# Macaron block in raw Bass: slot schedule of the FFN router mask, and the cross-engine waits around the shared PSUM banks

A Trainium2 kernel in raw Bass, reviewed for correctness before it was run.

## The reference

~~~python
import numpy as np
import jax
import jax.numpy as jnp
def _softmax(x, axis=-1):
    return jax.nn.softmax(x, axis=axis)
def _gelu(x):
    return jax.nn.gelu(x, approximate=True)
def _silu(x):
    return jax.nn.silu(x)
def _sigmoid(x):
    return jax.nn.sigmoid(x)
def _layernorm(x, axis=-1, eps=1e-05):
    m = jnp.mean(x, axis=axis, keepdims=True)
    v = jnp.var(x, axis=axis, keepdims=True)
    return (x - m) / jnp.sqrt(v + eps)
def _scatter_add(tgt, idx, src, axis=0):
    return tgt.at[idx].add(src)
def _segment_sum(src, seg, n):
    return jax.ops.segment_sum(src, seg, n)
kernel_name = 'mk_macaron_d1_jaxref_r8_c2c39a'
def setup_inputs(seed: int=0):
    np.random.seed(seed)
    _w = jnp.asarray
    def _L0_attn_setup():
        import jax, jax.numpy as jnp
        import numpy as np
        from jax import lax
        D_MODEL, D_STATE, D_CONV, EXPAND = (128, 16, 4, 2)
        D_INNER = EXPAND * D_MODEL
        DT_RANK = (D_MODEL + 15) // 16
        B, T = (4, 256)
        def _causal_depthwise_conv(xb, conv_w, conv_b):
            inp = xb.transpose(0, 2, 1)
            ker = conv_w[:, None, :]
            dn = lax.conv_dimension_numbers(inp.shape, ker.shape, ('NCH', 'OIH', 'NCH'))
            out = lax.conv_general_dilated(inp, ker, window_strides=(1,), padding=[(D_CONV - 1, 0)], dimension_numbers=dn, feature_group_count=D_INNER)
            return (out + conv_b[None, :, None]).transpose(0, 2, 1)
        key = jax.random.key(seed)
        ks = jax.random.split(key, 10)
        s = lambda fan_in: 1.0 / np.sqrt(fan_in)
        return {'x': jax.random.normal(ks[0], (B, T, D_MODEL), dtype=jnp.float32), 'in_proj_w': jax.random.normal(ks[1], (D_MODEL, 2 * D_INNER), dtype=jnp.float32) * s(D_MODEL), 'conv_w': jax.random.normal(ks[2], (D_INNER, D_CONV), dtype=jnp.float32) * s(D_CONV), 'conv_b': jax.random.normal(ks[3], (D_INNER,), dtype=jnp.float32) * 0.1, 'x_proj_w': jax.random.normal(ks[4], (D_INNER, DT_RANK + 2 * D_STATE), dtype=jnp.float32) * s(D_INNER), 'dt_proj_w': jax.random.normal(ks[5], (DT_RANK, D_INNER), dtype=jnp.float32) * s(DT_RANK), 'dt_proj_b': jax.random.normal(ks[6], (D_INNER,), dtype=jnp.float32) * 0.1, 'A_log': jax.random.normal(ks[7], (D_INNER, D_STATE), dtype=jnp.float32) * 0.5, 'D_param': jnp.ones((D_INNER,), dtype=jnp.float32), 'out_proj_w': jax.random.normal(ks[8], (D_INNER, D_MODEL), dtype=jnp.float32) * s(D_INNER)}
    _L0_attn_in = _L0_attn_setup()
    def _L0_ffn_setup():
        import jax, jax.numpy as jnp
        import numpy as np
        B, S, D, E, K = (2, 256, 128, 8, 2)
        H = 4 * D
        key = jax.random.key(seed)
        ks = jax.random.split(key, 6)
        x = jax.random.normal(ks[0], (B, S, D), dtype=jnp.float32)
        lim_g = np.sqrt(6.0 / (D + E)).astype(np.float32)
        W_gate = jax.random.uniform(ks[1], (D, E), minval=-lim_g, maxval=lim_g, dtype=jnp.float32)
        lim1 = np.sqrt(1.0 / D).astype(np.float32)
        lim2 = np.sqrt(1.0 / H).astype(np.float32)
        W1 = jax.random.uniform(ks[2], (E, D, H), minval=-lim1, maxval=lim1, dtype=jnp.float32)
        b1 = jax.random.uniform(ks[3], (E, H), minval=-lim1, maxval=lim1, dtype=jnp.float32)
        W2 = jax.random.uniform(ks[4], (E, H, D), minval=-lim2, maxval=lim2, dtype=jnp.float32)
        b2 = jax.random.uniform(ks[5], (E, D), minval=-lim2, maxval=lim2, dtype=jnp.float32)
        return {'x': x, 'W_gate': W_gate, 'W1': W1, 'b1': b1, 'W2': W2, 'b2': b2}
    _L0_ffn_in = _L0_ffn_setup()
    _d = {'L0_attn_x': _L0_attn_in['x'], 'L0_attn_in_proj_w': _L0_attn_in['in_proj_w'], 'L0_attn_conv_w': _L0_attn_in['conv_w'], 'L0_attn_conv_b': _L0_attn_in['conv_b'], 'L0_attn_x_proj_w': _L0_attn_in['x_proj_w'], 'L0_attn_dt_proj_w': _L0_attn_in['dt_proj_w'], 'L0_attn_dt_proj_b': _L0_attn_in['dt_proj_b'], 'L0_attn_A_log': _L0_attn_in['A_log'], 'L0_attn_D_param': _L0_attn_in['D_param'], 'L0_attn_out_proj_w': _L0_attn_in['out_proj_w'], 'L0_ffn_W_gate': _L0_ffn_in['W_gate'], 'L0_ffn_W1': _L0_ffn_in['W1'], 'L0_ffn_b1': _L0_ffn_in['b1'], 'L0_ffn_W2': _L0_ffn_in['W2'], 'L0_ffn_b2': _L0_ffn_in['b2']}
    _x0 = _d['L0_attn_x']
    _d['L0_attn_x'] = jax.random.normal(jax.random.fold_in(jax.random.key(seed), 1), (4, 512, 128), dtype=_x0.dtype)
    del _x0
    return _d
def reference(L0_attn_x, L0_attn_in_proj_w, L0_attn_conv_w, L0_attn_conv_b, L0_attn_x_proj_w, L0_attn_dt_proj_w, L0_attn_dt_proj_b, L0_attn_A_log, L0_attn_D_param, L0_attn_out_proj_w, L0_ffn_W_gate, L0_ffn_W1, L0_ffn_b1, L0_ffn_W2, L0_ffn_b2):
    def _L0_attn_ref(x, in_proj_w, conv_w, conv_b, x_proj_w, dt_proj_w, dt_proj_b, A_log, D_param, out_proj_w):
        import jax, jax.numpy as jnp
        import numpy as np
        from jax import lax
        D_MODEL, D_STATE, D_CONV, EXPAND = (128, 16, 4, 2)
        D_INNER = EXPAND * D_MODEL
        DT_RANK = (D_MODEL + 15) // 16
        B, T = (4, 256)
        def _causal_depthwise_conv(xb, conv_w, conv_b):
            inp = xb.transpose(0, 2, 1)
            ker = conv_w[:, None, :]
            dn = lax.conv_dimension_numbers(inp.shape, ker.shape, ('NCH', 'OIH', 'NCH'))
            out = lax.conv_general_dilated(inp, ker, window_strides=(1,), padding=[(D_CONV - 1, 0)], dimension_numbers=dn, feature_group_count=D_INNER)
            return (out + conv_b[None, :, None]).transpose(0, 2, 1)
        xz = x @ in_proj_w
        xb, z = jnp.split(xz, 2, axis=-1)
        xb = jax.nn.silu(_causal_depthwise_conv(xb, conv_w, conv_b))
        proj = xb @ x_proj_w
        dt = jax.nn.softplus(proj[..., :DT_RANK] @ dt_proj_w + dt_proj_b)
        b = proj[..., DT_RANK:DT_RANK + D_STATE]
        c = proj[..., DT_RANK + D_STATE:]
        a = -jnp.exp(A_log)
        def step(state, ts):
            u_t, dt_t, b_t, c_t = ts
            da = jnp.exp(dt_t[:, :, None] * a)
            dbu = dt_t[:, :, None] * b_t[:, None, :] * u_t[:, :, None]
            state = da * state + dbu
            y_t = jnp.einsum('bds,bs->bd', state, c_t)
            return (state, y_t)
        state0 = jnp.zeros((x.shape[0], D_INNER, D_STATE), dtype=x.dtype)
        to_t = lambda v: jnp.swapaxes(v, 0, 1)
        _, ys = lax.scan(step, state0, (to_t(xb), to_t(dt), to_t(b), to_t(c)))
        y = jnp.swapaxes(ys, 0, 1)
        y = (y + D_param * xb) * jax.nn.silu(z)
        return y @ out_proj_w
    def _L0_ffn_ref(x, W_gate, W1, b1, W2, b2):
        import jax, jax.numpy as jnp
        import numpy as np
        B, S, D, E, K = (2, 256, 128, 8, 2)
        H = 4 * D
        gate = jnp.einsum('bsd,de->bse', x, W_gate)
        kth = jax.lax.top_k(gate, K)[0][..., -1:]
        mask = jax.nn.softmax(jnp.where(gate >= kth, gate, -jnp.inf), axis=-1)
        h = jax.nn.relu(jnp.einsum('bsd,edh->bseh', x, W1) + b1)
        y = jnp.einsum('bseh,ehd->bsed', h, W2) + b2
        return (y * mask[..., None]).mean(axis=-2)
    x = L0_attn_x
    x = x + 0.5 * _L0_ffn_ref(_layernorm(x, axis=-1), L0_ffn_W_gate, L0_ffn_W1, L0_ffn_b1, L0_ffn_W2, L0_ffn_b2)
    x = x + _L0_attn_ref(_layernorm(x, axis=-1), L0_attn_in_proj_w, L0_attn_conv_w, L0_attn_conv_b, L0_attn_x_proj_w, L0_attn_dt_proj_w, L0_attn_dt_proj_b, L0_attn_A_log, L0_attn_D_param, L0_attn_out_proj_w)
    x = x + 0.5 * _L0_ffn_ref(_layernorm(x, axis=-1), L0_ffn_W_gate, L0_ffn_W1, L0_ffn_b1, L0_ffn_W2, L0_ffn_b2)
    return x
_drawn_inputs = setup_inputs
def setup_inputs(seed=0):
    import zlib
    import numpy as np
    out = dict(_drawn_inputs(seed))
    spreads = {'L0_attn_D_param': (1.0, 0.2)}
    factors = {'L0_ffn_W_gate': 3.018, 'L0_ffn_W1': 3.243, 'L0_ffn_b1': 26.881, 'L0_ffn_b2': 8.0}
    for name, (base, spread) in spreads.items():
        noise = np.random.default_rng([zlib.crc32(name.encode()), seed]).standard_normal(out[name].shape)
        drawn = base * np.exp(spread * noise) if base else spread * noise
        out[name] = jnp.asarray(drawn.astype(out[name].dtype))
    for name, factor in factors.items():
        out[name] = (out[name] * factor).astype(out[name].dtype)
    return out
~~~

## The kernel before

This version failed with a data race:

~~~text
PsumBankConflict: PSUM bank conflict (core 0): Activation READ(fs_ps) and the earlier PE WRITE(fs_ps) both use PSUM bank 4, partitions 0-31, and nothing orders them: the earlier instruction is PE instruction #179 and engine Activation is only synchronized with PE instructions through #171. Two engines may not access one 2048-byte PSUM bank within the same 32-partition quadrant at the same time, reads included and whether or not their bytes overlap (here partitions 0-127 on PE and 0-7 on Activation): the bank is one single-ported RAM per partition and the hardware does not arbitrate. On trn2 the NEFF runs to completion and NRT reports TRAINIUM_NC_ERROR_TYPE_PSUM_COLLISION (NRT_EXEC_COMPLETED_WITH_ERR, code 1004), a colliding read can return corrupted data and a colliding Activation or DVE write is mostly dropped; measured for every pairing of a PE write, an Activation read or write and a DVE read or write in one block, clean across quadrants and across banks. Order the two with a semaphore wait, or put them on different banks. (neuron-cc's scheduler fences such pairs, in a pass concourse does not run; Tile serializes the accesses to each PSUM bank.)
Prior Instruction I-2066 :  PE Matmult out=[dt.float32@fs_ps_set+384:[[512, 128], [1, 128]]] in=[dt.float32@ident_set:[[128, 128], [1, 128]], dt.float32@y_sum_set+384:[[512, 128], [1, 128]]] start_tensor_calc=True stop_tensor_calc=True is_transpose=True tile_size=(128, 128) tile_position=(0, 0)  update:S[f_back]++1
[cut]
~~~

~~~python
from contextlib import ExitStack
import concourse.bass as bass
from concourse import mybir
def macaron_kernel(nc, x, in_proj_w, conv_w, conv_b, x_proj_w, dt_proj_w, dt_proj_b, A_log, D_param,
                   out_proj_w, W_gate, W1, b1, W2, b2, ident_in, out):
    f32, f32r = mybir.dt.float32, mybir.dt.float32r
    ALU, ACT, AX = mybir.AluOpType, mybir.ActivationFunctionType, mybir.AxisListType
    P = 128
    B, T, D = x.shape
    TT = T // P
    E, _, H = W1.shape
    HT = H // P
    UNITS = E * HT
    DI = conv_w.shape[0]
    NH = DI // P
    TAPS = conv_w.shape[1]
    S = A_log.shape[1]
    R = dt_proj_w.shape[0]
    EPS = 1e-5
    FFN_SCALE = 0.5 / E
    ctx = ExitStack()
    with ctx:
        def sb(name, shape, dt=f32):
            return ctx.enter_context(nc.sbuf_tensor(name, shape, dt))
        def sem(name):
            return ctx.enter_context(nc.semaphore(name))
        ident = sb("ident", [P, P])
        w1_hi = sb("w1_hi", [P, E, H], f32r)
        w1_lo = sb("w1_lo", [P, E, H], f32r)
        w2 = sb("w2", [P, E, HT, D])
        VECS = UNITS + 3 * NH
        vec_rows = sb("vec_rows", [VECS, P])
        vec_cols = sb("vec_cols", [P, VECS])
        b2_sb = sb("b2_sb", [E, D])
        w_gate = sb("w_gate", [P, E])
        in_hi = sb("in_hi", [P, 2 * DI], f32r)
        in_lo = sb("in_lo", [P, 2 * DI], f32r)
        conv_sb = sb("conv_sb", [P, NH, TAPS])
        conv_half = sb("conv_half", [P, NH, TAPS])
        convb_half = sb("convb_half", [P, NH])
        xproj_sb = sb("xproj_sb", [P, NH, 2 * S + R])
        dtw_sb = sb("dtw_sb", [2 * S + R, DI])
        alog_sb = sb("alog_sb", [P, NH, S])
        aexp_sb = sb("aexp_sb", [P, NH, S])
        a_neg = sb("a_neg", [P, NH, S])
        convb_sb, dtb_sb, dskip_sb = (vec_cols[:, UNITS + i * NH:UNITS + (i + 1) * NH] for i in range(3))
        outp_sb = sb("outp_sb", [P, NH, D])
        outp_half = sb("outp_half", [P, NH, D])
        spread = sb("spread", [4 * S, 2 * S, P], f32r)
        neg_half = sb("neg_half", [P, TT])
        unused = sb("unused", [P, 1])
        xres = sb("xres", [P, B, TT, D])
        f_stat = sb("f_stat", [P, TT, 6])
        f_mv = sb("f_mv", [P, TT, 2])
        f_var = sb("f_var", [P, TT])
        f_rstd = sb("f_rstd", [P, TT])
        f_norm = sb("f_norm", [P, TT, D])
        f_xT = sb("f_xT", [P, T])
        f_xhi = sb("f_xhi", [P, T], f32r)
        f_xlo = sb("f_xlo", [P, T], f32r)
        gate = sb("gate", [P, TT, E])
        top = sb("top", [P, TT, 8])
        gshift = sb("gshift", [P, TT, E])
        gkeep = sb("gkeep", [P, TT, E])
        gexp = sb("gexp", [P, TT, E])
        gsum = sb("gsum", [P, TT])
        grec = sb("grec", [P, TT])
        mask = sb("mask", [P, TT, E])
        maskT = sb("maskT", [E, T])
        mask_bc = sb("mask_bc", [P, E, T])
        NHB = 4
        hid = sb("hid", [P, NHB, T])
        y_part = sb("y_part", [P, 2, T])
        y_sum = sb("y_sum", [P, T])
        m_stat = sb("m_stat", [P, TT, 6])
        m_mv = sb("m_mv", [P, TT, 2])
        m_var = sb("m_var", [P, TT])
        m_rstd = sb("m_rstd", [P, TT])
        m_xhi = sb("m_xhi", [P, T], f32r)
        m_xlo = sb("m_xlo", [P, T], f32r)
        xpad = sb("xpad", [P, NH, TAPS - 1 + T])
        zg = sb("zg", [P, 2, NH, T])
        u = sb("u", [P, 2, NH, T])
        conv = sb("conv", [P, NH, T])
        conv_th = sb("conv_th", [P, NH, T])
        bc = sb("bc", [4 * S, T], f32r)
        dt_low = sb("dt_low", [2 * S + R, T])
        dt = sb("dt", [P, NH, T])
        dtu = sb("dtu", [P, NH, T])
        decay = sb("decay", [P, 2, NH, T])
        inject = sb("inject", [P, 2, NH, T])
        state = sb("state", [P, 2, NH, T])
        read = sb("read", [P, 2, NH, T])
        y_ssm = sb("y_ssm", [P, NH, T])
        z_th, dt_lin, dt_abs = conv_th, conv, conv_th
        w1_stage = [buf[:, i, :, :].rearrange("p h t -> p (h t)")[:, j * H:(j + 1) * H]
                    for buf in (decay, inject) for i in range(2) for j in range(NH * T // H)]
        in_stage = state[:, 0, 0, 0:2 * DI]
        m_norm = conv[:, :, :].rearrange("p h (q d) -> p (h q) d", d=D)
        mask_dram = nc.dram_tensor("mask_dram", (3, E, T), f32).ap()
        def pb(name):
            return ctx.enter_context(nc.psum_tensor(name, [P, T], f32))
        z_ps = [pb("z_ps0"), pb("z_ps1")]
        ye_ps = [pb("ye_ps0"), pb("ye_ps1")]
        fs_ps = pb("fs_ps")
        ms_ps = pb("ms_ps")
        b_ps = pb("b_ps")
        c_ps = pb("c_ps")
        ld_x = [sem(f"ld_x{b}") for b in range(B)]
        ld_w1 = [sem(f"ld_w1_{e}") for e in range(E)]
        ld_w2 = [sem(f"ld_w2_{i}") for i in range(4)]
        ld_small = sem("ld_small")
        ld_mix = sem("ld_mix")
        w1_hi_done = sem("w1_hi_done")
        w1_lo_done = sem("w1_lo_done")
        vec_turned = sem("vec_turned")
        vec_ready = sem("vec_ready")
        const_set = sem("const_set")
        spread_set = sem("spread_set")
        mix_prep = sem("mix_prep")
        mix_exp = sem("mix_exp")
        mix_split = sem("mix_split")
        x_written = sem("x_written")
        f_ln, f_pow = sem("f_ln"), sem("f_pow")
        f_turned, f_copied, f_hi, f_lo = sem("f_turned"), sem("f_copied"), sem("f_hi"), sem("f_lo")
        f_gated, f_route, f_exp = sem("f_gated"), sem("f_route"), sem("f_exp")
        f_bias = sem("f_bias")
        f_mturned, f_mcopied = sem("f_mturned"), sem("f_mcopied")
        mask_out, mask_in = sem("mask_out"), [sem(f"mask_in{c}") for c in range(E // 2)]
        f_up, f_relu, f_down = sem("f_up"), sem("f_relu"), sem("f_down")
        f_scaled, f_added, f_back = sem("f_scaled"), sem("f_added"), sem("f_back")
        m_ln, m_pow = sem("m_ln"), sem("m_pow")
        m_turned, m_hi, m_lo = sem("m_turned"), sem("m_hi"), sem("m_lo")
        m_inproj, m_evac, m_conv, m_tanh = sem("m_inproj"), sem("m_evac"), sem("m_conv"), sem("m_tanh")
        m_gz, m_u, m_xproj, m_bchi, m_bclo = sem("m_gz"), sem("m_u"), sem("m_xproj"), sem("m_bchi"), sem("m_bclo")
        m_dtproj, m_soft, m_dt, m_dtu = sem("m_dtproj"), sem("m_soft"), sem("m_dt"), sem("m_dtu")
        m_B, m_C, m_decay, m_inject = sem("m_B"), sem("m_C"), sem("m_decay"), sem("m_inject")
        m_scan, m_read, m_sum = sem("m_scan"), sem("m_read"), sem("m_sum")
        m_y, m_outproj = sem("m_y"), sem("m_outproj")
        stored = sem("stored")
        def pass_steps(n, own, following, last=False):
            steps = []
            for i in range(UNITS):
                steps.append(("F", i, n))
                if n > 0:
                    steps += [("F", name, n - 1) for name, at in END.items() if at == i]
                steps += [("F", name, n) for name, at in own.items() if at == i]
                steps += [("F", ("scale", e), n) for e in range(E - 1) if i == SCALE_AT(e)]
                steps += [("F", ("add", e), n) for e in range(1, E - 1) if i == SCALE_AT(e) + 1]
                steps += [("F", name, n + 1) for name, at in following.items() if at == i]
            steps.append(("F", "tail", n))
            steps += [("F", name, n) for name in END] if last else [("F", "split", n + 1)]
            return steps
        END = {("scale", E - 1): 1, ("add", E - 1): 2, "epi": 4}
        def SCALE_AT(e):
            return max(HT * e + HT + 2, HT + 5)
        EARLY_HEAD = dict(ln=8, turn=12, gate=14, route=15, mask=21, bias=23)
        LATE_MASK = dict(gate=0, route=0, mask=3, bias=4)
        FIRST = [("F", s, 0) for s in ("ln", "turn", "split")] + pass_steps(0, LATE_MASK, dict(ln=10, turn=14))
        LOOP_F = (pass_steps(1, LATE_MASK, EARLY_HEAD) + pass_steps(2, {}, dict(ln=26, turn=29))
                  + pass_steps(3, LATE_MASK, dict(ln=27, turn=30)))
        LAST = pass_steps(1, LATE_MASK, {}, last=True)
        M_PLAN = [(None, 5), ("ln", 0, 2.5), ("turn", 0, 1.5)]
        M_PLAN += [(("inproj", j), 0, 1) for j in range(2 * NH)] + [("conv", 0, 4), ("xproj", 0, 1),
                                                                    ("dtproj", 0, 1), ("soft", 0, 1)]
        EARLY = {S - 7: ["ln"], S - 6: ["turn"], S - 5: [("inproj", 0)], S - 4: [("inproj", 1)],
                 S - 3: [("inproj", 2)], S - 2: [("inproj", 3)], S - 1: ["conv"]}
        for st in range(S):
            M_PLAN += [(name, 1, 0) for name in EARLY.get(st, [])] + [(st, 0, 2.0)]
        M_PLAN += [("xproj", 1, 1), ("gather", 0, 1), ("dtproj", 1, 1), ("epi", 0, 1), ("soft", 1, 1)]
        M_PLAN += [(st, 1, 2.0) for st in range(S)] + [("gather", 1, 1), ("epi", 1, 0)]
        def weave():
            steps, at, units = [], 0, 0
            for name, *place in M_PLAN:
                if name is not None:
                    steps.append(("M", name, place[0]))
                units += place[-1]
                while at < len(LOOP_F) and not (isinstance(LOOP_F[at][1], int)
                                                and UNITS * (LOOP_F[at][2] - 1) + LOOP_F[at][1] >= int(units)):
                    steps.append(LOOP_F[at])
                    at += 1
            return steps + LOOP_F[at:]
        LOOP = weave()
        def behind(later, earlier):
            assert LOOP.index(later) > LOOP.index(earlier), (later, earlier)
        behind(("M", "ln", 0), ("F", "epi", 0))
        behind(("M", "ln", 1), ("F", "epi", 1))
        behind(("F", "ln", 3), ("M", "epi", 0))
        behind(("F", "ln", 4), ("M", "epi", 1))
        LOOP_PASSES = 3
        WRITES = ("bias", "epi")
        def written(steps, upto=None):
            return sum(st[1] in WRITES for st in steps[:upto])
        def run(step_f, step_m, fori):
            for i, (_, st, n) in enumerate(FIRST):
                step_f(st, n, n, n % 3, written(FIRST, i))
            with fori(0, 2) as k:
                for i, (kind, st, n) in enumerate(LOOP):
                    w = None
                    if st in WRITES or st == "ln":
                        w = k * written(LOOP) + (written(FIRST) + written(LOOP, i))
                    if kind == "F":
                        b = k * -1 + n if 1 <= n <= 3 else k * 3
                        step_f(st, k * LOOP_PASSES + n, b, n % 3, w)
                    else:
                        step_m(st, k * 2 + n, n, w)
            for i, (_, st, n) in enumerate(LAST):
                step_f(st, 2 * B - 2 + n, B - 2 + n, n % 3, written(FIRST) + 2 * written(LOOP) + written(LAST, i))
        def at_start(g):
            return isinstance(g, int) and g == 0
        block = ctx.enter_context(nc.Block())
        @block.sync
        def _(sp):
            xv = x.rearrange("b (t p) d -> b p t d", p=P)
            ov = out.rearrange("b (t p) d -> b p t d", p=P)
            sp.dma_start(xres[:, 0, :, :], xv[0]).then_inc(ld_x[0], 16)
            sp.dma_start(ident[:, :], ident_in).then_inc(ld_small, 16)
            sp.dma_start(w_gate[:, :], W_gate).then_inc(ld_small, 16)
            sp.dma_start(vec_rows[0:UNITS, :], b1.rearrange("e (h p) -> (e h) p", p=P)).then_inc(ld_small, 16)
            for i, v in enumerate((conv_b, dt_proj_b, D_param)):
                sp.dma_start(vec_rows[UNITS + i * NH:UNITS + (i + 1) * NH, :],
                             v.rearrange("(h p) -> h p", p=P)).then_inc(ld_small, 16)
            sp.dma_start(b2_sb[:, :], b2).then_inc(ld_small, 16)
            for e in range(E):
                sp.dma_start(w1_stage[e], W1[e]).then_inc(ld_w1[e], 16)
                if e % 2 == 1:
                    sp.dma_start(w2[:, e - 1:e + 1, :, :],
                                 W2[e - 1:e + 1].rearrange("e (h p) d -> p e h d", p=P)).then_inc(ld_w2[e // 2], 16)
            for b in range(1, B):
                sp.dma_start(xres[:, b, :, :], xv[b]).then_inc(ld_x[b], 16)
            sp.dma_start(in_stage, in_proj_w).then_inc(ld_mix, 16)
            sp.dma_start(conv_sb[:, :, :], conv_w.rearrange("(h p) k -> p h k", p=P)).then_inc(ld_mix, 16)
            xpv = x_proj_w.rearrange("(h p) r -> p h r", p=P)
            sp.dma_start(xproj_sb[:, :, 0:2 * S], xpv[:, :, R:R + 2 * S]).then_inc(ld_mix, 16)
            sp.dma_start(xproj_sb[:, :, 2 * S:], xpv[:, :, 0:R]).then_inc(ld_mix, 16)
            sp.dma_start(dtw_sb[2 * S:, :], dt_proj_w).then_inc(ld_mix, 16)
            sp.dma_start(alog_sb[:, :, :], A_log.rearrange("(h p) s -> p h s", p=P)).then_inc(ld_mix, 16)
            sp.dma_start(outp_sb[:, :, :], out_proj_w.rearrange("(h p) d -> p h d", p=P)).then_inc(ld_mix, 16)
            def step_f(st, g, b, r, w):
                if st != "mask":
                    return
                sp.wait_ge(f_mcopied, g + 1)
                sp.dma_start(mask_dram[r], maskT[:, :]).then_inc(mask_out, 16)
                for c in range(E // 2):
                    if c == 0:
                        sp.wait_ge(mask_out, 16 * g + 16)
                    elif not at_start(g):
                        sp.wait_ge(f_scaled, E * g - (E - 2 * c - 2))
                    sp.dma_start(mask_bc[:, 2 * c:2 * c + 2, :].rearrange("p e t -> p (e t)"),
                                 mask_dram[r, 2 * c:2 * c + 2, :].rearrange("e t -> (e t)").partition_broadcast(P))\
                        .then_inc(mask_in[c], 16)
            run(step_f, lambda *_: None, sp.Fori)
            for b in range(B):
                total = written(FIRST) + 2 * written(LOOP) + written(LAST)
                sp.wait_ge(x_written, total if b == B - 1 else total - 1)
                sp.dma_start(ov[b], xres[:, b, :, :]).then_inc(stored, 16)
            sp.wait_ge(stored, 16 * B)
        @block.gpsimd
        def _(pool):
            nc.gpsimd.memset(neg_half[:, :], -0.5).then_inc(const_set, 1)
            nc.gpsimd.memset(xpad[:, :, 0:TAPS - 1], 0.0).then_inc(const_set, 1)
            pool.wait_ge(const_set, 2)
            def make_spread():
                pool.wait_ge(ld_small, 112)
                for r in (0, 2 * S):
                    if r:
                        pool.wait_ge(spread_set, 1)
                    src = ident[r:r + 2 * S, r:r + 2 * S].unsqueeze(2).to_broadcast([2 * S, 2 * S, P])
                    nc.gpsimd.tensor_copy(spread[r:r + 2 * S, :, :], src).then_inc(spread_set, 1)
                pool.wait_ge(spread_set, 2)
            def step_f(st, g, b, r, w):
                if st == "ln":
                    pool.wait_ge(f_ln, 4 * g + 3)
                    nc.gpsimd.tensor_tensor(f_rstd[:, :], f_var[:, :], neg_half[:, :], ALU.pow).then_inc(f_pow, 1)
                if at_start(g) and st == HT:
                    make_spread()
                if isinstance(st, tuple) and st[0] == "add":
                    add(g, st[1])
            def add(g, e):
                pool.wait_ge(f_scaled, E * g + e + 1)
                if e >= 2:
                    pool.wait_ge(f_added, (E - 1) * g + e - 1)
                nc.gpsimd.tensor_tensor(y_sum[:, :], y_sum[:, :], y_part[:, e % 2, :], ALU.add).then_inc(f_added, 1)
            def step_m(st, m, h2, w):
                if st == "ln":
                    pool.wait_ge(m_ln, 4 * m + 3)
                    nc.gpsimd.tensor_tensor(m_rstd[:, :], m_var[:, :], neg_half[:, :], ALU.pow).then_inc(m_pow, 1)
                if isinstance(st, int) and st >= 1:
                    pool.wait_ge(m_read, S * m + st + 1)
                    if st >= 2:
                        pool.wait_ge(m_sum, (S - 1) * m + st - 1)
                    nc.gpsimd.tensor_tensor(y_ssm[:, :, :], y_ssm[:, :, :], read[:, st % 2, :, :], ALU.add)\
                        .then_inc(m_sum, 1)
            run(step_f, step_m, pool.Fori)
        @block.scalar
        def _(act):
            act.wait_ge(vec_turned, 1)
            nc.scalar.copy(vec_cols[:, :], fs_ps[:, 0:VECS]).then_inc(vec_ready, 1)
            def w1_high(e):
                act.wait_ge(ld_w1[e], 16)
                nc.scalar.copy(w1_hi[:, e, :], w1_stage[e]).then_inc(w1_hi_done, 1)
            def mixer_weights():
                act.wait_ge(ld_mix, 112)
                nc.scalar.copy(in_hi[:, :], in_stage).then_inc(mix_exp, 1)
                nc.scalar.activation(aexp_sb[:, :, :], alog_sb[:, :, :], ACT.Exp).then_inc(mix_exp, 1)
            def step_f(st, g, b, r, w):
                if st == "turn":
                    act.wait_ge(f_turned, g + 1)
                    nc.scalar.copy(f_xT[:, :], fs_ps[:, :]).then_inc(f_copied, 1)
                if st == "split":
                    act.wait_ge(f_copied, g + 1)
                    nc.scalar.copy(f_xhi[:, :], f_xT[:, :]).then_inc(f_hi, 1)
                    if at_start(g):
                        w1_high(0)
                        w1_high(1)
                if st == "route":
                    act.wait_ge(f_route, 8 * g + 3)
                    nc.scalar.activation(gexp[:, :, :], gshift[:, :, :], ACT.Exp).then_inc(f_exp, 1)
                if st == "mask":
                    act.wait_ge(f_mturned, g + 1)
                    nc.scalar.copy(maskT[:, :], fs_ps[0:E, :]).then_inc(f_mcopied, 1)
                if isinstance(st, int):
                    if at_start(g) and st % HT == 0 and st // HT + 2 < E:
                        w1_high(st // HT + 2)
                    if at_start(g) and st == 5 * HT + 2:
                        mixer_weights()
                    act.wait_ge(f_up, UNITS * g + st + 1)
                    if not (at_start(g) and st < NHB):
                        act.wait_ge(f_down, UNITS * g + st - NHB + 1)
                    nc.scalar.activation(hid[:, st % NHB, :], z_ps[st % 2][:, :], ACT.Relu,
                                         bias=vec_cols[:, st:st + 1]).then_inc(f_relu, 1)
            def decays(m, s):
                if s == 0:
                    act.wait_ge(m_dt, m + 1)
                if not (isinstance(m, int) and m == 0 and s < 2):
                    if s >= 2:
                        act.wait_ge(m_scan, NH * (S * m + s - 1))
                for h in range(NH):
                    nc.scalar.activation(decay[:, s % 2, h, :], dt[:, h, :], ACT.Exp,
                                         scale=a_neg[:, h, s:s + 1]).then_inc(m_decay, 1)
            def step_m(st, m, h2, w):
                if st == "turn":
                    act.wait_ge(m_turned, m + 1)
                    nc.scalar.copy(m_xhi[:, :], ms_ps[:, :]).then_inc(m_hi, 1)
                if isinstance(st, tuple) and st[0] == "inproj":
                    j = st[1]
                    act.wait_ge(m_inproj, 2 * NH * m + j + 1)
                    if j < NH:
                        nc.scalar.copy(xpad[:, j, TAPS - 1:], ms_ps[:, :]).then_inc(m_evac, 1)
                    else:
                        nc.scalar.copy(zg[:, h2, j - NH, :], ms_ps[:, :])
                        nc.scalar.activation(z_th[:, j - NH, :], ms_ps[:, :], ACT.Tanh, scale=0.5).then_inc(m_evac, 1)
                if st == "conv":
                    act.wait_ge(m_conv, NH * TAPS * m + NH * TAPS)
                    act.wait_ge(m_gz, m + 1)
                    nc.scalar.activation(conv_th[:, :, :], conv[:, :, :], ACT.Tanh).then_inc(m_tanh, 1)
                if st == "xproj":
                    act.wait_ge(m_xproj, m + 1)
                    nc.scalar.copy(bc[0:2 * S, :], ms_ps[0:2 * S, :]).then_inc(m_bchi, 1)
                    nc.scalar.copy(dt_low[2 * S:, :], ms_ps[2 * S:2 * S + R, :]).then_inc(m_bchi, 1)
                if st == "dtproj":
                    for h in range(NH):
                        ps = (b_ps, c_ps)[h]
                        act.wait_ge(m_dtproj, NH * m + h + 1)
                        nc.scalar.activation(dt_lin[:, h, :], ps[:, :], ACT.Identity, bias=dtb_sb[:, h:h + 1])
                        nc.scalar.activation(dt_abs[:, h, :], ps[:, :], ACT.Abs, bias=dtb_sb[:, h:h + 1])\
                            .then_inc(m_soft, 1)
                    act.wait_ge(m_soft, 4 * m + 2)
                    nc.scalar.activation(dt_abs[:, :, :], dt_abs[:, :, :], ACT.Exp, scale=-1.0).then_inc(m_soft, 1)
                    act.wait_ge(m_soft, 4 * m + 3)
                    nc.scalar.activation(dt_abs[:, :, :], dt_abs[:, :, :], ACT.Ln, bias=1.0).then_inc(m_soft, 1)
                if st == "soft":
                    decays(m, 0)
                if isinstance(st, int) and st + 1 < S:
                    decays(m, st + 1)
            run(step_f, step_m, act.Fori)
        @block.tensor
        def _(pe):
            pe.wait_ge(ld_small, 112)
            nc.tensor.transpose(fs_ps[:, 0:VECS], vec_rows[:, :], ident[0:VECS, 0:VECS]).then_inc(vec_turned, 1)
            pe.wait_ge(vec_ready, 1)
            def down(g, i):
                e, ht = i // HT, i % HT
                pe.wait_ge(f_relu, UNITS * g + i + 1)
                if ht == 0 and not (at_start(g) and e < 2):
                    pe.wait_ge(f_scaled, E * g + e - 1)
                if at_start(g) and ht == 0 and e % 2 == 0:
                    pe.wait_ge(ld_w2[e // 2], 16)
                nc.tensor.matmul(ye_ps[e % 2][:, :], w2[:, e, ht, :], hid[:, i % NHB, :],
                                 start=(ht == 0), stop=(ht == HT - 1)).then_inc(f_down, 1)
            def step_f(st, g, b, r, w):
                if st == "turn":
                    pe.wait_ge(f_ln, 4 * g + 4)
                    for t in range(TT):
                        mm = nc.tensor.transpose(fs_ps[:, t * P:(t + 1) * P], f_norm[:, t, :], ident[:, :])
                    mm.then_inc(f_turned, 1)
                if st == "gate":
                    pe.wait_ge(f_copied, g + 1)
                    for t in range(TT):
                        mm = nc.tensor.matmul(fs_ps[:, t * E:(t + 1) * E], f_xT[:, t * P:(t + 1) * P], w_gate[:, :],
                                              start=True, stop=True)
                    mm.then_inc(f_gated, 1)
                if st == "mask":
                    pe.wait_ge(f_route, 8 * g + 8)
                    for t in range(TT):
                        mm = nc.tensor.transpose(fs_ps[0:E, t * P:(t + 1) * P], mask[:, t, :], ident[:, :])
                    mm.then_inc(f_mturned, 1)
                if isinstance(st, int):
                    e = st // HT
                    if st == 0:
                        pe.wait_ge(f_lo, g + 1)
                    if at_start(g) and st % HT == 0:
                        pe.wait_ge(w1_lo_done, e + 1)
                    if not (at_start(g) and st < 2):
                        pe.wait_ge(f_relu, UNITS * g + st - 1)
                    cols = slice((st % HT) * P, (st % HT + 1) * P)
                    for i, (w, v) in enumerate(((w1_hi, f_xhi), (w1_hi, f_xlo), (w1_lo, f_xhi))):
                        mm = nc.tensor.matmul(z_ps[st % 2][:, :], w[:, e, cols], v[:, :], start=(i == 0), stop=(i == 2))
                    mm.then_inc(f_up, 1)
                    if st >= 2:
                        down(g, st - 2)
                if st == "tail":
                    down(g, UNITS - 2)
                    down(g, UNITS - 1)
                if st == "epi":
                    pe.wait_ge(f_added, (E - 1) * g + E - 1)
                    for t in range(TT):
                        cols = slice(t * P, (t + 1) * P)
                        mm = nc.tensor.transpose(fs_ps[:, cols], y_sum[:, cols], ident[:, :])
                    mm.then_inc(f_back, 1)
                if st == "bias":
                    pe.wait_ge(f_mcopied, g + 1)
                    for t in range(TT):
                        cols = slice(t * P, (t + 1) * P)
                        mm = nc.tensor.matmul(fs_ps[:, cols], maskT[:, cols], b2_sb[:, :], start=True, stop=True)
                    mm.then_inc(f_bias, 1)
            def spread_row(ps, j):
                return nc.tensor.matmul(ps[:, :], spread[:, j, :], bc[:, :], start=True, stop=True)
            def step_m(st, m, h2, w):
                if st == "turn":
                    pe.wait_ge(m_ln, 4 * m + 4)
                    for t in range(TT):
                        mm = nc.tensor.transpose(ms_ps[:, t * P:(t + 1) * P], m_norm[:, t, :], ident[:, :])
                    mm.then_inc(m_turned, 1)
                if isinstance(st, tuple) and st[0] == "inproj":
                    j = st[1]
                    if j == 0:
                        pe.wait_ge(m_lo, m + 1)
                        pe.wait_ge(mix_split, 1)
                    else:
                        pe.wait_ge(m_evac, 2 * NH * m + j)
                    cols = slice(j * P, (j + 1) * P)
                    for i, (w_, v) in enumerate(((in_hi, m_xhi), (in_hi, m_xlo), (in_lo, m_xhi))):
                        mm = nc.tensor.matmul(ms_ps[:, :], w_[:, cols], v[:, :], start=(i == 0), stop=(i == 2))
                    mm.then_inc(m_inproj, 1)
                if st == "xproj":
                    pe.wait_ge(m_u, m + 1)
                    pe.wait_ge(m_evac, 2 * NH * m + 4)
                    for h in range(NH):
                        mm = nc.tensor.matmul(ms_ps[0:2 * S + R, :], xproj_sb[:, h, :], u[:, h2, h, :],
                                              start=(h == 0), stop=(h == NH - 1))
                    mm.then_inc(m_xproj, 1)
                if st == "dtproj":
                    pe.wait_ge(m_bchi, 2 * m + 2)
                    for h in range(NH):
                        ps = (b_ps, c_ps)[h]
                        nc.tensor.matmul(ps[:, :], dtw_sb[2 * S:, h * P:(h + 1) * P], dt_low[2 * S:, :],
                                         start=True, stop=True).then_inc(m_dtproj, 1)
                if st == "soft":
                    pe.wait_ge(m_bclo, m + 1)
                    pe.wait_ge(m_soft, 4 * m + 2)
                    pe.wait_ge(spread_set, 2)
                    spread_row(b_ps, 0).then_inc(m_B, 1)
                if isinstance(st, int):
                    if st >= 1:
                        pe.wait_ge(m_read, S * m + st)
                    spread_row(c_ps, S + st).then_inc(m_C, 1)
                    if st + 1 < S:
                        pe.wait_ge(m_inject, S * m + st + 1)
                        spread_row(b_ps, st + 1).then_inc(m_B, 1)
                if st == "epi":
                    pe.wait_ge(m_y, 3 * m + 3)
                    for t in range(TT):
                        cols = slice(t * P, (t + 1) * P)
                        for h in range(NH):
                            mm = nc.tensor.matmul(ms_ps[:, cols], y_ssm[:, h, cols], outp_half[:, h, :],
                                                  start=(h == 0), stop=(h == NH - 1))
                    mm.then_inc(m_outproj, 1)
            run(step_f, step_m, pe.Fori)
        @block.vector
        def _(dve):
            def w1_low(e):
                dve.wait_ge(w1_hi_done, e + 1)
                nc.vector.tensor_tensor(w1_lo[:, e, :], w1_stage[e], w1_hi[:, e, :].bitcast(f32), ALU.subtract)\
                    .then_inc(w1_lo_done, 1)
            def mixer_weights():
                dve.wait_ge(mix_exp, 2)
                nc.vector.tensor_tensor(in_lo[:, :], in_stage, in_hi[:, :].bitcast(f32), ALU.subtract).then_inc(mix_split, 1)
                nc.vector.tensor_scalar(a_neg[:, :, :], aexp_sb[:, :, :], -1.0, None, ALU.mult).then_inc(mix_prep, 1)
                nc.vector.tensor_scalar(conv_half[:, :, :], conv_sb[:, :, :], 0.5, None, ALU.mult).then_inc(mix_prep, 1)
                nc.vector.tensor_scalar(convb_half[:, :], convb_sb[:, :], 0.5, None, ALU.mult).then_inc(mix_prep, 1)
                nc.vector.tensor_scalar(outp_half[:, :, :], outp_sb[:, :, :], 0.5, None, ALU.mult).then_inc(mix_prep, 1)
                dve.wait_ge(mix_prep, 4)
            def layer_norm(src, stat, mv, var, rstd, norm, ln, power, n):
                nc.vector.memset(unused[:, :], 0.0)
                for t in range(TT):
                    ins = nc.vector.bn_stats(stat[:, t, :], src(t))
                ins.then_inc(ln, 1)
                dve.wait_ge(ln, 4 * n + 1)
                nc.vector.memset(unused[:, :], 0.0)
                for t in range(TT):
                    ins = nc.vector.bn_aggr(mv[:, t, :], stat[:, t, :])
                ins.then_inc(ln, 1)
                dve.wait_ge(ln, 4 * n + 2)
                nc.vector.tensor_scalar(var[:, :], mv[:, :, 1], EPS, None, ALU.add).then_inc(ln, 1)
                dve.wait_ge(power, n + 1)
                for t in range(TT):
                    ins = nc.vector.tensor_scalar(norm[:, t, :], src(t), mv[:, t, 0:1], rstd[:, t:t + 1],
                                                  ALU.subtract, ALU.mult)
                ins.then_inc(ln, 1)
            def per_token(v, j):
                return v[:, :, j:j + 1].to_broadcast([P, TT, E])
            def scale(g, e):
                dve.wait_ge(f_down, UNITS * g + HT * (e + 1))
                if e % 2 == 0:
                    dve.wait_ge(mask_in[e // 2], 16 * g + 16)
                if e >= 3:
                    dve.wait_ge(f_added, (E - 1) * g + e - 2)
                dst = y_sum[:, :] if e == 0 else y_part[:, e % 2, :]
                nc.vector.tensor_tensor(dst, ye_ps[e % 2][:, :], mask_bc[:, e, :], ALU.mult).then_inc(f_scaled, 1)
            def step_f(st, g, b, r, w):
                if st == "ln":
                    if isinstance(g, int) and g < B:
                        dve.wait_ge(ld_x[g], 16)
                        if g == 1:
                            for later in ld_x[2:]:
                                dve.wait_ge(later, 16)
                    if not at_start(g):
                        dve.wait_ge(x_written, w)
                    layer_norm(lambda t: xres[:, b, t, :], f_stat, f_mv, f_var, f_rstd, f_norm, f_ln, f_pow, g)
                if st == "split":
                    dve.wait_ge(f_hi, g + 1)
                    nc.vector.tensor_tensor(f_xlo[:, :], f_xT[:, :], f_xhi[:, :].bitcast(f32), ALU.subtract)\
                        .then_inc(f_lo, 1)
                    if at_start(g):
                        w1_low(0)
                        w1_low(1)
                if st == "route":
                    q = 8 * g
                    dve.wait_ge(f_gated, g + 1)
                    nc.vector.tensor_copy(gate[:, :, :], fs_ps[:, 0:TT * E].rearrange("p (t e) -> p t e", e=E))\
                        .then_inc(f_route, 1)
                    dve.wait_ge(f_route, q + 1)
                    nc.vector.memset(unused[:, :], 0.0)
                    for t in range(TT):
                        ins = nc.vector.max(top[:, t, :], gate[:, t, :])
                    ins.then_inc(f_route, 1)
                    dve.wait_ge(f_route, q + 2)
                    nc.vector.tensor_tensor(gshift[:, :, :], gate[:, :, :], per_token(top, 0), ALU.subtract).then_inc(f_route, 1)
                    nc.vector.tensor_tensor(gkeep[:, :, :], gate[:, :, :], per_token(top, 1), ALU.is_ge).then_inc(f_route, 1)
                    dve.wait_ge(f_route, q + 4)
                    dve.wait_ge(f_exp, g + 1)
                    nc.vector.tensor_tensor(gexp[:, :, :], gexp[:, :, :], gkeep[:, :, :], ALU.mult).then_inc(f_route, 1)
                    dve.wait_ge(f_route, q + 5)
                    nc.vector.tensor_reduce(gsum[:, :], gexp[:, :, :], AX.X, ALU.add).then_inc(f_route, 1)
                    dve.wait_ge(f_route, q + 6)
                    nc.vector.reciprocal(grec[:, :], gsum[:, :]).then_inc(f_route, 1)
                    dve.wait_ge(f_route, q + 7)
                    nc.vector.scalar_tensor_tensor(out=mask[:, :, :], in0=gexp[:, :, :], scalar=FFN_SCALE,
                                                   in1=grec[:, :].unsqueeze(2).to_broadcast([P, TT, E]),
                                                   op0=ALU.mult, op1=ALU.mult).then_inc(f_route, 1)
                if at_start(g) and isinstance(st, int) and st % HT == 0 and st // HT + 2 < E:
                    w1_low(st // HT + 2)
                if at_start(g) and st == 5 * HT + 2:
                    mixer_weights()
                if isinstance(st, tuple) and st[0] == "scale":
                    scale(g, st[1])
                if st == "bias":
                    dve.wait_ge(f_bias, g + 1)
                    if not at_start(g):
                        dve.wait_ge(x_written, w)
                    xb = xres[:, b, :, :].rearrange("p t d -> p (t d)")
                    nc.vector.tensor_tensor(xb, fs_ps[:, :], xb, ALU.add).then_inc(x_written, 1)
                if st == "epi":
                    dve.wait_ge(f_back, g + 1)
                    dve.wait_ge(x_written, w)
                    xb = xres[:, b, :, :].rearrange("p t d -> p (t d)")
                    nc.vector.tensor_tensor(xb, fs_ps[:, :], xb, ALU.add).then_inc(x_written, 1)
            def halves(ps):
                return ps[:, :].unsqueeze(1).to_broadcast([P, NH, T])
            def inject_step(m, s):
                dve.wait_ge(m_B, S * m + s + 1)
                nc.vector.tensor_tensor(inject[:, s % 2, :, :], dtu[:, :, :], halves(b_ps), ALU.mult).then_inc(m_inject, 1)
            def step_m(st, m, h2, w):
                if st == "ln":
                    dve.wait_ge(x_written, w)
                    layer_norm(lambda t: xres[:, m, t, :], m_stat, m_mv, m_var, m_rstd, m_norm, m_ln, m_pow, m)
                if st == "turn":
                    dve.wait_ge(m_hi, m + 1)
                    nc.vector.tensor_tensor(m_xlo[:, :], ms_ps[:, :], m_xhi[:, :].bitcast(f32), ALU.subtract)\
                        .then_inc(m_lo, 1)
                if st == "conv":
                    dve.wait_ge(m_evac, 2 * NH * m + NH)
                    dve.wait_ge(const_set, 2)
                    for k in range(TAPS):
                        for h in range(NH):
                            n = NH * k + h
                            if k == 0:
                                ins = nc.vector.tensor_scalar(conv[:, h, :], xpad[:, h, 0:T], conv_half[:, h, 0:1],
                                                              convb_half[:, h:h + 1], ALU.mult, ALU.add)
                            else:
                                dve.wait_ge(m_conv, NH * TAPS * m + n - 1)
                                ins = nc.vector.scalar_tensor_tensor(
                                    out=conv[:, h, :], in0=xpad[:, h, k:k + T], scalar=conv_half[:, h, k:k + 1],
                                    in1=conv[:, h, :], op0=ALU.mult, op1=ALU.add)
                            ins.then_inc(m_conv, 1)
                    dve.wait_ge(m_evac, 2 * NH * m + 2 * NH)
                    nc.vector.scalar_tensor_tensor(out=zg[:, h2], in0=z_th[:, :, :], scalar=1.0, in1=zg[:, h2],
                                                   op0=ALU.add, op1=ALU.mult).then_inc(m_gz, 1)
                    dve.wait_ge(m_tanh, m + 1)
                    nc.vector.scalar_tensor_tensor(out=u[:, h2], in0=conv_th[:, :, :], scalar=1.0, in1=conv[:, :, :],
                                                   op0=ALU.add, op1=ALU.mult).then_inc(m_u, 1)
                if st == "xproj":
                    dve.wait_ge(m_bchi, 2 * m + 1)
                    nc.vector.tensor_tensor(bc[2 * S:4 * S, :], ms_ps[0:2 * S, :], bc[0:2 * S, :].bitcast(f32), ALU.subtract)\
                        .then_inc(m_bclo, 1)
                if st == "soft":
                    dve.wait_ge(m_soft, 4 * m + 4)
                    nc.vector.scalar_tensor_tensor(out=dt[:, :, :], in0=dt_lin[:, :, :], scalar=0.0, in1=dt_abs[:, :, :],
                                                   op0=ALU.max, op1=ALU.add).then_inc(m_dt, 1)
                    dve.wait_ge(m_dt, m + 1)
                    dve.wait_ge(m_u, m + 1)
                    nc.vector.tensor_tensor(dtu[:, :, :], dt[:, :, :], u[:, h2], ALU.mult).then_inc(m_dtu, 1)
                    dve.wait_ge(m_dtu, m + 1)
                    inject_step(m, 0)
                if isinstance(st, int):
                    n = S * m + st
                    dve.wait_ge(m_inject, n + 1)
                    for h in range(NH):
                        dve.wait_ge(m_decay, NH * n + h + 1)
                        nc.vector.tensor_tensor_scan(state[:, st % 2, h, :], decay[:, st % 2, h, :],
                                                     inject[:, st % 2, h, :], 0.0, ALU.mult, ALU.add).then_inc(m_scan, 1)
                    if st + 1 < S:
                        inject_step(m, st + 1)
                    dve.wait_ge(m_scan, NH * n + NH)
                    dve.wait_ge(m_C, n + 1)
                    if st >= 3:
                        dve.wait_ge(m_sum, (S - 1) * m + st - 2)
                    dst = y_ssm[:, :, :] if st == 0 else read[:, st % 2, :, :]
                    nc.vector.tensor_tensor(dst, state[:, st % 2, :, :], halves(c_ps), ALU.mult).then_inc(m_read, 1)
                if st == "gather":
                    dve.wait_ge(m_sum, (S - 1) * m + S - 1)
                    for h in range(NH):
                        ins = nc.vector.scalar_tensor_tensor(out=y_ssm[:, h, :], in0=u[:, h2, h, :], scalar=dskip_sb[:, h:h + 1],
                                                             in1=y_ssm[:, h, :], op0=ALU.mult, op1=ALU.add)
                        ins.then_inc(m_y, 1)
                    dve.wait_ge(m_y, 3 * m + 2)
                    dve.wait_ge(m_gz, m + 1)
                    nc.vector.tensor_tensor(y_ssm[:, :, :], y_ssm[:, :, :], zg[:, h2], ALU.mult).then_inc(m_y, 1)
                if st == "epi":
                    dve.wait_ge(m_outproj, m + 1)
                    dve.wait_ge(x_written, w)
                    xb = xres[:, m, :, :].rearrange("p t d -> p (t d)")
                    nc.vector.tensor_tensor(xb, ms_ps[:, :], xb, ALU.add).then_inc(x_written, 1)
            run(step_f, step_m, dve.Fori)
_INS = ["L0_attn_x", "L0_attn_in_proj_w", "L0_attn_conv_w", "L0_attn_conv_b", "L0_attn_x_proj_w",
        "L0_attn_dt_proj_w", "L0_attn_dt_proj_b", "L0_attn_A_log", "L0_attn_D_param", "L0_attn_out_proj_w",
        "L0_ffn_W_gate", "L0_ffn_W1", "L0_ffn_b1", "L0_ffn_W2", "L0_ffn_b2"]
def kernel(**inputs):
    import numpy as _np
    import concourse.bacc as _bacc
    from concourse import mybir as _mybir
    from concourse.bass_utils import run_bass_kernel_spmd as _run
    nc = _bacc.Bacc("TRN2", target_bir_lowering=False, num_devices=1)
    arrays, args = {}, []
    for name in _INS:
        a = _np.ascontiguousarray(inputs[name])
        arrays[f"in_{name}_dram"] = a
        args.append(nc.dram_tensor(f"in_{name}_dram", a.shape, _mybir.dt.from_np(a.dtype), kind="ExternalInput").ap())
    ident = _np.eye(128, dtype=_np.float32)
    arrays["in_ident_dram"] = ident
    args.append(nc.dram_tensor("in_ident_dram", ident.shape, _mybir.dt.float32, kind="ExternalInput").ap())
    shape = tuple(inputs["L0_attn_x"].shape)
    args.append(nc.dram_tensor("out_0_dram", shape, _mybir.dt.float32, kind="ExternalOutput").ap())
    macaron_kernel(nc, *args)
    r = _run(nc, [arrays], core_ids=[0])
    return r.results[0]["out_0_dram"]
~~~

## The change

The kernel runs FFN, Mamba-style mixer and FFN over four batches, weaving eight FFN passes and four mixer passes into one order that every engine follows. One PSUM bank, `fs_ps`, serves the FFN's transposes, gate logits, mask, bias and residual output in turn. The change moves a pass's late mask and bias to slots 5 and 6, behind the previous pass's residual at slot 4, and makes PE wait for that residual to be read before it writes the mask. It also makes the second mixer's dt projection wait until the first mixer's last state has been read out of `b_ps` and `c_ps`.

~~~diff
--- before.py
+++ after.py
@@ -152,11 +152,11 @@
             steps += [("F", name, n) for name in END] if last else [("F", "split", n + 1)]
             return steps
         END = {("scale", E - 1): 1, ("add", E - 1): 2, "epi": 4}
         def SCALE_AT(e):
-            return max(HT * e + HT + 2, HT + 5)
+            return max(HT * e + HT + 2, 2 * HT + 1)
         EARLY_HEAD = dict(ln=8, turn=12, gate=14, route=15, mask=21, bias=23)
-        LATE_MASK = dict(gate=0, route=0, mask=3, bias=4)
+        LATE_MASK = dict(gate=0, route=0, mask=5, bias=6)
         FIRST = [("F", s, 0) for s in ("ln", "turn", "split")] + pass_steps(0, LATE_MASK, dict(ln=10, turn=14))
         LOOP_F = (pass_steps(1, LATE_MASK, EARLY_HEAD) + pass_steps(2, {}, dict(ln=26, turn=29))
                   + pass_steps(3, LATE_MASK, dict(ln=27, turn=30)))
         LAST = pass_steps(1, LATE_MASK, {}, last=True)
@@ -196,9 +196,9 @@
                 step_f(st, n, n, n % 3, written(FIRST, i))
             with fori(0, 2) as k:
                 for i, (kind, st, n) in enumerate(LOOP):
                     w = None
-                    if st in WRITES or st == "ln":
+                    if st in WRITES + ("ln", "mask"):
                         w = k * written(LOOP) + (written(FIRST) + written(LOOP, i))
                     if kind == "F":
                         b = k * -1 + n if 1 <= n <= 3 else k * 3
                         step_f(st, k * LOOP_PASSES + n, b, n % 3, w)
@@ -401,8 +401,10 @@
                                               start=True, stop=True)
                     mm.then_inc(f_gated, 1)
                 if st == "mask":
                     pe.wait_ge(f_route, 8 * g + 8)
+                    if not at_start(g):
+                        pe.wait_ge(x_written, w)
                     for t in range(TT):
                         mm = nc.tensor.transpose(fs_ps[0:E, t * P:(t + 1) * P], mask[:, t, :], ident[:, :])
                     mm.then_inc(f_mturned, 1)
                 if isinstance(st, int):
@@ -461,8 +463,10 @@
                                               start=(h == 0), stop=(h == NH - 1))
                     mm.then_inc(m_xproj, 1)
                 if st == "dtproj":
                     pe.wait_ge(m_bchi, 2 * m + 2)
+                    if h2 == 1:
+                        pe.wait_ge(m_read, S * m)
                     for h in range(NH):
                         ps = (b_ps, c_ps)[h]
                         nc.tensor.matmul(ps[:, :], dtw_sb[2 * S:, h * P:(h + 1) * P], dt_low[2 * S:, :],
                                          start=True, stop=True).then_inc(m_dtproj, 1)
~~~

## The check

The check is the build for the chip, then a run in the instruction-level simulator with its race detector on. The run must end, and the outputs must be finite and agree with the reference within bounds. The ways it can end:

A. it passes
B. a data race: two accesses to the same memory (SBUF, PSUM or DRAM) that nothing orders, a PSUM bank conflict among them
C. a semaphore race: a wait that different increments can meet, or an increment or clear that is not ordered with a wait and can change what the wait sees
D. deadlock or hang: instructions wait on each other for ever, whether the build finds the cycle, the simulator stops, or the run times out
E. NaN or inf turns up in an output or on the way
F. wrong values: finite, but they differ from the reference by more than the check allows
G. a read of memory that was never written or still holds another tile's data, or an access out of bounds
H. the build refuses the kernel: no space, an operand or instruction that the hardware rules do not allow, or a check of the builder such as low-precision accumulation
I. the chip stops the program with an error

## The review, before the run

Sizes: E=8, HT=4, UNITS=32, NH=2, S=16. There are passes g=0..7 and mixers m=0..3. `2 * HT + 1` equals the old `HT + 5` (9), so the scale slots do not move.

**`fs_ps`, the bank that failed.** The PSUM page forbids two engines in one bank and quadrant at once, reads included, so every hand-off needs an edge. A late pass runs in this order:
- turn to gate: Activation reads; PE waits `f_copied, g + 1`.
- gate (slot 0) to epi of the previous pass (slot 4): DVE copies the logits in route. PE's epi waits `f_added`, from Pool, which waits on scale 7. DVE runs scale 7 at slot 1, after route.
- epi to mask (slot 5): DVE reads, then increments `x_written`. PE now has `pe.wait_ge(x_written, w)`, and `w` counts that epi.
- mask to bias (slot 6): Activation reads; PE waits `f_mcopied`.
- bias to next turn: DVE's ln waits `x_written, w`; PE waits `f_ln, 4 * g + 4`.

The early head (turn 12, gate 14, route 15, mask 21, bias 23) uses the same waits. Its bias read precedes the next epi through scale 7 and `f_added`. LAST ends with scale, add and epi, ordered likewise. Old PE #179 was the pass-1 epi, with the mask at #171; that pair is now reversed and fenced.

**Count of `x_written`.** FIRST has 1 write, LOOP has 6 FFN plus 2 mixer writes, and LAST has 3: 1+2·8+3=20, which is 8 biases, 8 epis and 4 mixer epis. Only DVE increments. `w` is now built for "mask" in LOOP as well; the sole mask in FIRST is g=0 and skips the wait. Every counted write lies earlier in the shared order, so PE cannot wait on its own future.

**`b_ps`/`c_ps`.** dtproj 1 precedes epi 0 in PE order, so nothing else covers mixer 0's state-15 read. `m_read, S * m` with m=2k+1 gives 16 and 48, exactly all earlier reads. The last inject is covered because DVE waits on `m_inject` before that read. For h2=0 at m=2, PE's epi of m=1 already waited on `m_y`, behind `m_sum` and `m_read`. After dtproj, `m_soft, 4 * m + 2` protects both banks.

**`ms_ps`.** Early turn 1 follows soft 0, which waited `m_bclo`; dtproj 0 waited `m_bchi`. Epi 0 after xproj 1 is covered by dtproj 1's `m_bchi` wait and by `m_y`, because DVE's gather 0 follows its xproj read. The remaining Activation/DVE overlap in xproj touches different quadrants (rows 32–39 and 0–31).

**Mask path.** Scale 0 stays at slot 9, after mask 5. Rewriting `maskT` is safe: `f_route` for g follows scale 0 of g-1, which waited `mask_in[0]`, hence `mask_out`. `mask_bc` pairs 1–3 wait `f_scaled` at 8g-4, 8g-2 and 8g; pair 0 is covered by route following scale 1. `mask_dram` rotates over three slots.

**Other reuse.**
- `ye_ps`: `E * g + e - 1` is the scale two experts back.
- `y_sum`: scale 0 at 9 follows DVE's epi, which waited `f_back`.
- `conv`/`conv_th` under `m_norm`, `dt_lin`, `z_th`, `dt_abs`: after DVE's last read, `dt_lin` and `dt_abs` come through `m_u`, `z_th` through `m_lo`, the tanh into `conv_th` through `m_gz`, and `m_norm` through `m_dt`.
- `y_ssm` for m=1: the DVE write waits `m_C`, which PE issues after epi 0.
- `xres`: FFN ln 3 and 4 stay behind mixer epis 0 and 1; the `behind` asserts are unaffected.

**Deadlock.** PE's down at unit 10 needs scale 0, which needs mask 5; all come earlier in the order.

**Numerics.** Nothing arithmetic changed. Gate logits stay fp32, the hi/lo splits are intact, and softplus and tanh-silu are stable. A top-2 flip near a tie is a small risk.

Least trust: the `fs_ps` rotation across the loop's back edge and the early-mixer overlap, because the old run stopped in the first trip's pass 1 and exercised none of it.

A 0.82, B 0.07, C 0.02, D 0.02, E 0.01, F 0.03, G 0.01, H 0.01, I 0.01
Forecast: A.

## The result

The version passed the check.

## Why

**The old failure, counted out.** In the old order a late mask sat at slot 3. The previous pass's `epi` and the current pass's `bias` both sat at slot 4, `epi` first. Counting data instructions on PE from 1:

- The vector transpose is 1. The turn of pass 0 adds 4, units and downs of pass 0 add 128, its gate, mask and bias add 12, and the turn of pass 1 adds 4. FIRST ends at #149.
- In the first loop trip, pass 1 adds 3 (unit 0), 4 (gate), 3, 4 and 4 (units 1 to 3) and 4 (mask), ending at #171.
- Unit 4 adds 4, and the four `epi` transposes of pass 0 end at #179.

Both numbers match the message. The `y_sum` transposes could overwrite `fs_ps` while Activation still read rows 0-7 for `maskT`, since PE's `epi` waits only for `f_added`.

**Mask after epilogue.** `mask=5, bias=6` puts the mask behind `epi` at slot 4. The order alone would not be enough. `pe.wait_ge(f_route, 8 * g + 8)` is met by DVE's route at slot 0, before DVE reads the residual. `pe.wait_ge(x_written, w)` supplies the missing edge. For pass 1 of the first trip, `w` is 2: bias 0 and epilogue 0. Without it, the mask transposes could overwrite rows 0-7 under DVE's read. With the wait but the old slots, `epi` could still land on the mask.

**Bias after mask.** PE's `pe.wait_ge(f_mcopied, g + 1)` holds the bias until Activation has copied the mask. In the old order the bias followed `epi` with no wait for DVE's residual read; the new order closes that hole as well.

**The next writer of `fs_ps`.** A turn after the first waits `f_ln`, which DVE raises after its latest bias or residual read of the bank. An early bias at slot 23 is followed by `epi`, whose `f_added` depends on scale 7, and DVE runs scale 7 after that bias.

**The count `w`.** Only DVE raises `x_written`: 1 in FIRST, 8 in each of two trips, 3 in LAST, 20 in all. The edit `if st in WRITES + ("ln", "mask"):` gives the mask a value inside the loop; otherwise PE would receive `None`. Every counted write stands earlier in the shared order, so PE never waits for a write that depends on its own later work.

**`b_ps` and `c_ps`.** Mixer 1's dt projection follows mixer 0's state 15 on PE. At state 15 PE had waited for only 15 reads, and `m_bchi` comes from Activation. So nothing older orders DVE's sixteenth read of `c_ps` before the new write. `pe.wait_ge(m_read, S * m)` gives 16 in the first trip and 48 in the second. A value one lower would leave that last read open. For mixer 2, PE's earlier wait on `m_y` reaches back through `m_sum` to `m_read`.

**Scale slots.** `2 * HT + 1` and `HT + 5` are both 9, so scale 0 still follows the mask and no scale moved.

**What is not settled.** The failing run proves only the mask and epilogue overlap. The slot move without the new wait, the wait without the move, and the version without the `m_read` wait are each not run. That they would fail is read from the code.

## On a chip

By the tool message and the Trainium skill's page "PSUM — Partial Sum Buffer", hardware does not arbitrate PSUM banks, so the waits checked here carry the safety there as well. The skill's page "ScalarE: Activation LUTs" says Exp is a table fit with errors of up to 165 ULP measured. Whether the router picks the same two experts near a tie on a chip is shown by nothing here.

## The review in hindsight

The forecast of A at 0.82 was right. The deciding step was following `fs_ps` through every hand-off and finding that "PE now has `pe.wait_ge(x_written, w)`, and `w` counts that epi", then checking the total of 20. The second was seeing that "nothing else covers mixer 0's state-15 read" and working `S * m` out to 16 and 48.

One detail is wrong: "Old PE #179 was the pass-1 epi". It is pass 0's `epi`, run at slot 4 of pass 1, because `END` steps are emitted with `n - 1`. Counting PE's instructions gives 171 for the last mask transpose of pass 1 and 179 for the last epilogue transpose of pass 0. The slip does not touch the verdict, but that `n - 1` is why two passes meet in one bank there.

## What to carry to other kernels

When a software pipeline lets steps of two passes share one PSUM bank, list the bank's users in emitted order and name, for each access, the wait that orders it after the last access from another engine in the same 32-partition quadrant, a read after a read included. Moving a step to a later slot does not by itself order it against another engine; the reader there must still be covered by a semaphore edge raised once its read has completed, which an existing wait may or may not give. After one race report is fixed, look for the same pattern in the other shared banks, since a report of one conflict says nothing of later ones.
